# A change to a kernel

A Trainium2 kernel in raw Bass. Each change is traced through the code before it is run; then its result is given, and at the end why.

## The inputs

From the reference program:

~~~python
kernel_name = 'mk_xattn_ffn_d1_seqx_r4_0f6ec2'
~~~

The reference program's inputs, by name, type and shape:

~~~text
x: float32 [16, 256, 256]
ctx_1024: float32 [16, 256, 256]
L0_ffn_w_gate: float32 [704, 256]
L0_ffn_w_up: float32 [704, 256]
L0_ffn_w_down: float32 [256, 704]
~~~

## The kernel

This version passes the check below. Parts that the changes do not touch are left out, as marked.

~~~python
import concourse.bass as bass
from concourse import mybir
from contextlib import ExitStack
fp32 = mybir.dt.float32
bf16 = mybir.dt.bfloat16
int32 = mybir.dt.int32
ALU = mybir.AluOpType
ACT = mybir.ActivationFunctionType
AX = mybir.AxisListType
B, S, D = 16, 256, 256
H, DK = 16, 16
QT = S // 128
FI = 704
BLK = 16
TILES = B * QT
NT = 6
FH = FI // 2
HG = 4
NG = H // HG
EPS = 1e-5
PROD = 6 * DK
MAGIC, ONE, UP, TINY = 2.0 ** 22, 1 + 2.0 ** -21, 1 + 2.0 ** -23, 1e-12
WCOLS = 3 * NT * D
WS = WCOLS // B
LOTS = 8 + NT
ROWS = PROD + 2
RING = 4
CONSTS = 8
AHEAD = 24
LEAD = 3
class Step:
    def __init__(self, first, count, period, i=None):
        self.first, self.count, self.period, self.i = first, count, period, i
    def item(self, off):
        t = self.first + off
        return t if self.i is None else self.i * self.period + t
    def times(self, off, per, more=0):
        t = max(per * (self.first + off) + more, 0)
        return t if self.i is None else self.i * (self.period * per) + t
    def turn(self, off, ring, per=1):
        t = per * ((self.first + off) // ring + 1)
        return t if self.i is None else self.i * (self.period // ring * per) + t
    def slot(self, off, ring):
        return (self.first + off) % ring
    def has(self, off):
        return 0 <= self.first + off < self.count
def steps(eng, body, begin, start, turns, period, end, count):
    for t in range(begin, start):
        body(Step(t, count, period))
    with eng.Fori(0, turns) as i:
        for c in range(period):
            body(Step(start + c, count, period, i))
    for t in range(start + turns * period, end):
        body(Step(t, count, period))
def attention_steps(eng, body, start=1):
    steps(eng, body, -LEAD, start, (B - LEAD - 1) // RING, RING, B - 1, B)
def ffn_steps(eng, body):
    steps(eng, body, 0, 5, (TILES - 8) // 2, 2, TILES + 3, TILES)
def program(nc, x, ctx_in, wg_in, wu_in, wd_in, out):
    x_d = x.rearrange("b (q p) c -> p (b q) c", p=128)
    c_d = ctx_in.rearrange("b (q p) c -> p (b q) c", p=128)
    o_d = out.rearrange("b (q p) c -> p (b q) c", p=128)
    es = ExitStack()
    with es:
        def sb(name, shape, dt=fp32):
            return es.enter_context(nc.sbuf_tensor(name, shape, dt))
        def pb(name, shape, dt=fp32):
            return es.enter_context(nc.psum_tensor(name, shape, dt))
        def sem(name):
            return es.enter_context(nc.semaphore(name))
        X1 = sb("X1", [128, TILES * D])
        W = sb("W", [128, WCOLS])
        WN = [W[:, m * NT * D:(m + 1) * NT * D].rearrange("p (r c) -> p r c", c=D) for m in range(2)]
        WD = W[:, 2 * NT * D:].rearrange("p (r c) -> p r c", r=2)
        WC = sb("WC", [128, WS])
# ... lines 76 to 78 left out
        below = sb("below", [128, 1])
        mhalf, ones = sb("mhalf", [128, QT]), sb("ones", [128, (ROWS - PROD) * H * S // 128], bf16)
        C = [sb(f"C{r}", [128, QT, D]) for r in range(RING)]
        QN = sb("QN", [128, QT, 2, DK, H // 2])
        REST = sb("REST", [128, QT, 2, DK, H // 2])
        KB = [sb(f"KB{r}", [128, 3, QT, 2, DK, H // 2], bf16) for r in range(2)]
        QB = [sb(f"QB{r}", [128, 3, QT, 2, DK, H // 2], bf16) for r in range(2)]
        KP = [sb(f"KP{r}", [128, 3, 512], bf16) for r in range(2)]
        QP = [sb(f"QP{r}", [128, 3, 512], bf16) for r in range(2)]
        KS = [sb(f"KS{r}", [128, H, S], bf16) for r in range(RING)]
        QS = [sb(f"QS{r}", [128, H, S], bf16) for r in range(RING)]
        VA = [sb(f"VA{r}", [128, QT, H, 32]) for r in range(2)]
        P = [sb(f"P{r}", [128, HG, QT, S]) for r in range(2)]
        OT = [sb(f"OT{r}", [128, NG, S]) for r in range(2)]
        stats = sb("stats", [128, QT, 6])
        mv = sb("mv", [128, QT, 2])
        ve = [sb(f"ve{r}", [128, QT]) for r in range(2)]
        rstd = [sb(f"rstd{r}", [128, QT]) for r in range(2)]
        MF = [sb(f"MF{r}", [128, QT, H]) for r in range(2)]
        MP = [sb(f"MP{r}", [128, QT, 2, H], bf16) for r in range(2)]
        MT = [sb(f"MT{r}", [2 * H, S], bf16) for r in range(2)]
        rden = sb("rden", [128, H])
        onrm = [sb(f"onrm{q}", [128, H, DK]) for q in range(QT)]
        fstats, fmv = sb("fstats", [128, 6]), [sb(f"fmv{r}", [128, 2]) for r in range(2)]
        fve = [sb(f"fve{r}", [128, 1]) for r in range(2)]
        frstd = [sb(f"frstd{r}", [128, 1]) for r in range(2)]
        xmax, xscale, xinv = ([sb(f"{n}{r}", [128, D // BLK]) for r in range(2)] for n in ("xmax", "xscale", "xinv"))
        hmax, hscale, hinv = ([sb(f"{n}{r}", [128, FI // BLK]) for r in range(2)] for n in ("hmax", "hscale", "hinv"))
        def carve(stack, *widths):
            words, at, carved = stack[:, :, :].rearrange("p h t -> p (h t)").bitcast(fp32), 0, []
            for w in widths:
                carved.append(words[:, at:at + w])
                at += w
            return carved
        WTR = [carve(z, 2 * FI)[0].rearrange("p (k c) -> p k c", k=2) for z in (KS[0], QS[0])]
        WDT = carve(KS[1], NT * D)[0].rearrange("p (k c) -> p k c", c=D)
        XN0, XN1, XC0, XC1, XQ0, XQ1, XT0, XT1 = carve(QS[1], *[D] * 8)
        XN = [XN0, XN1]
        XC = [XC0, XC1]
        XQ = [XQ0, XQ1]
        XT = [z.rearrange("p (k c) -> p k c", k=2) for z in (XT0, XT1)]
        (HN0, HC0, SG0), (HN1, HC1, SG1) = (carve(z, FI, FI, FH) for z in (KS[2], QS[2]))
        HN = [HN0, HN1]
        HC = [HC0, HC1]
        SG = [SG0, SG1]
        (HQ0, HQ1, OB0), (HT0, HT1, OB1) = (carve(z, NT * 128, NT * 128, D) for z in (KS[3], QS[3]))
        HQ = [HQ0, HQ1]
        HT = [z.rearrange("p (k c) -> p k c", k=NT) for z in (HT0, HT1)]
        OB = [OB0, OB1]
        SC = [pb(f"SC{r}", [128, QT, S]) for r in range(3)]
        MX = [pb(f"MX{r}", [128, QT, S]) for r in range(2)]
        PV = pb("PV", [128, 2, S])
        T = pb("T", [128, 2, 512])
        TA, TB = T[:, 0, :], T[:, 1, :]
        TA16, TB16 = TA.bitcast(bf16), TB.bitcast(bf16)
        GP = [MX[0][:, :, :].rearrange("p q s -> p (q s)")[:, 0:FH], SC[0][:, :, :].rearrange("p q s -> p (q s)")[:, 0:FH]]
        UPP = [PV[:, :, :].rearrange("p q s -> p (q s)")[:, 0:FH], SC[1][:, :, :].rearrange("p q s -> p (q s)")[:, 0:FH]]
        DP = SC[2][:, 0, :]
        XP = MX[1][:, 0, :].rearrange("p (k c) -> p k c", k=2)
        HP = T[:, :, :].rearrange("p a (b c) -> p (a b) c", c=128)[:, 0:NT, :]
        loaded = [sem(f"loaded{r}") for r in range(RING)]
        stacked = [sem(f"stacked{r}") for r in range(RING)]
        m_stacked = [sem(f"m_stacked{r}") for r in range(2)]
        consts = sem("consts")
        ve_ready, rstd_ready, qn_ready = sem("ve_ready"), sem("rstd_ready"), sem("qn_ready")
        stats_seq, parts_seq = sem("stats_seq"), sem("parts_seq")
        k_tr, q_tr, m_tr, o_tr = sem("k_tr"), sem("q_tr"), sem("m_tr"), sem("o_tr")
        k_parts, q_parts = sem("k_parts"), sem("q_parts")
        k_out, q_out = sem("k_out"), sem("q_out")
        v_ready = sem("v_ready")
        mx_ready, mx_done = sem("mx_ready"), sem("mx_done")
        m_hi, m_parts, mt_ready = sem("m_hi"), sem("m_parts"), sem("mt_ready")
        sc_ready, exp_done = sem("sc_ready"), sem("exp_done")
        pv_done, pv_out = sem("pv_done"), sem("pv_out")
        o_den, o_norm, x1_ready = sem("o_den"), sem("o_norm"), sem("x1_ready")
        w_zeroed, w_loaded = sem("w_zeroed"), sem("w_loaded")
        w_seq, w_scaled, w_abs, w_c, w_grid, w_done = (sem(n) for n in
            ("w_seq", "w_scaled", "w_abs", "w_c", "w_grid", "w_done"))
        ones_ready, ones_out = sem("ones_ready"), sem("ones_out")
        w_tr, w_out = sem("w_tr"), sem("w_out")
        zeroed = sem("zeroed")
        h_abs, x_abs = sem("h_abs"), sem("x_abs")
        f_seq, fve_ready, frstd_ready = sem("f_seq"), sem("fve_ready"), sem("frstd_ready")
        x_seq, xc_ready, x_pool, xq_ready = sem("x_seq"), sem("xc_ready"), sem("x_pool"), sem("xq_ready")
        xp_ready, xt_ready, gu_ready, silu_done, h_done = (sem(n) for n in
            ("xp_ready", "xt_ready", "gu_ready", "silu_done", "h_done"))
        h_seq, hc_ready, h_pool, hq_ready = sem("h_seq"), sem("hc_ready"), sem("h_pool"), sem("hq_ready")
        hp_ready, ht_ready, down_ready, out_ready = (sem(n) for n in ("hp_ready", "ht_ready", "down_ready", "out_ready"))
        stored = [sem(f"stored{r}") for r in range(2)]
        passed = sem("passed")
        block = es.enter_context(nc.Block())
        def tiles(b):
            return bass.ds(b * (QT * D), QT * D)
        def gate(eng):
            eng.sem_inc(passed, 1)
        def by_parity(cols):
            return cols.rearrange("p (a e d) -> p e d a", e=2, d=DK)
        def tile(t):
            return X1[:, bass.ds(t * D, D)]
        def blocks(z):
            return z.rearrange("p (b k) -> p b k", k=BLK)
        def each(z):
            return z.unsqueeze(2).to_broadcast([128, z.shape[1], BLK])
        lots = []
        for m in range(2):
            for k in range(2):
                for a in range(2):
                    rs = range(3 * a, 3 * a + 3)
                    lots.append((WTR[m][:, k, 384 * a:min(FI, 384 * a + 384)],
                                 [WN[m][0:min(128, FI - 128 * r), r, 128 * k:128 * (k + 1)] for r in rs]))
        for c in range(NT):
            lots.append((WDT[:, c, :], [WD[:, r, 128 * c:128 * (c + 1)] for r in range(2)]))
        def w_bank(n):
            return MX[n % 2][:, :, :].rearrange("p q s -> p (q s)")
        def wslice(st, off):
            return W[:, bass.ds(st.item(off) * WS, WS)]
        @block.sync
        def _(sp):
            def load(b, r):
                sp.dma_start(X1[:, tiles(b)].rearrange("p (q c) -> p q c", q=QT),
                             x_d[:, bass.ds(b * QT, QT), :]).then_inc(loaded[r], 16)
                sp.dma_start(C[r][:, :, :], c_d[:, bass.ds(b * QT, QT), :]).then_inc(loaded[r], 16)
            def stack(dst, parts, order, r):
                for j, p in enumerate(order):
                    sp.dma_start(dst[DK * j:DK * (j + 1), :, :].rearrange("d h t -> d (h t)"),
                                 parts[:, p, :]).then_inc(stacked[r], 16)
# ... lines 205 to 218 left out
            def attention_step(st):
                if st.first >= 0 and st.has(RING):
                    sp.wait_ge(v_ready, st.times(0, 1, 1))
                    gate(sp)
                    load(st.item(RING), st.slot(RING, RING))
                if st.has(LEAD):
                    r = st.slot(LEAD, RING)
                    sp.wait_ge(k_out, st.times(LEAD, 3, 3))
                    gate(sp)
                    sp.wait_ge(sc_ready, st.times(0, H, 1))
                    gate(sp)
                    stack(KS[r], KP[st.slot(LEAD, 2)], (0, 1, 2, 0, 1, 0), r)
                if st.has(1):
                    sp.wait_ge(mt_ready, st.times(1, 1, 1))
                    gate(sp)
                    r = st.slot(1, 2)
                    sp.dma_start(QS[st.slot(1, RING)][PROD:ROWS, :, :].rearrange("d h t -> d (h t)"),
                                 MT[r][:, :]).then_inc(m_stacked[r], 16)
                if st.has(LEAD):
                    sp.wait_ge(q_out, st.times(LEAD, 3, 3))
                    gate(sp)
                    stack(QS[r_q(st)], QP[st.slot(LEAD, 2)], (0, 0, 0, 1, 1, 2), r_q(st))
            def r_q(st):
                return st.slot(LEAD, RING)
            def ffn_step(st):
                if st.has(-3):
                    r = st.slot(-3, 2)
                    sp.wait_ge(out_ready, st.times(-3, 1, 1))
                    gate(sp)
                    sp.dma_start(o_d[:, bass.ds(st.item(-3), 1), :].rearrange("p a c -> p (a c)"),
                                 OB[r][:, :]).then_inc(stored[r], 16)
            attention_steps(sp, attention_step, start=0)
            for t in (-3, -2):
                ffn_step(Step(t, TILES, 2))
            attention_step(Step(B - 1, B, RING))
            ffn_step(Step(-1, TILES, 2))
            attention_step(Step(B, B, RING))
            ffn_steps(sp, ffn_step)
            for r in range(2):
                sp.wait_ge(stored[r], 16 * (TILES // 2))
        @block.gpsimd
        def _(pool):
            nc.gpsimd.memset(WN[0][64:128, NT - 1, :], 0.0).then_inc(w_zeroed, 1)
            nc.gpsimd.memset(WN[1][64:128, NT - 1, :], 0.0).then_inc(w_zeroed, 1)
            pool.wait_ge(w_zeroed, 2)
            for r in range(2):
                nc.gpsimd.memset(WD[:, r, FI:], 0.0).then_inc(w_zeroed, 1)
            pool.wait_ge(w_zeroed, 4)
            nc.gpsimd.memset(ident[:, :], 0.0).then_inc(consts, 1)
            nc.gpsimd.memset(identb[:, :], 0.0).then_inc(consts, 1)
            pool.wait_ge(consts, 2)
            for m in (ident, identb):
                nc.gpsimd.affine_select(out=m[:, :], in_=m[:, :], compare_op=ALU.not_equal, fill=1.0,
                                        base=0, pattern=[[-1, 128]], channel_multiplier=1).then_inc(consts, 1)
            nc.gpsimd.memset(below[:, :], -MAGIC * ONE).then_inc(consts, 1)
            nc.gpsimd.memset(mhalf[:, :], -0.5).then_inc(consts, 1)
            for r, first in enumerate((sc_ready, o_tr)):
                nc.gpsimd.memset(VA[r][:, :, :, DK:DK + 1], 1.0).then_inc(first, 1)
            pool.wait_ge(sc_ready, 1)
            pool.wait_ge(o_tr, 1)
            for r in range(2):
                nc.gpsimd.memset(VA[r][:, :, :, DK + 1:32], 0.0).then_inc(consts, 1)
            pool.wait_ge(consts, CONSTS)
            def split(source, parts, seq, done, st):
                for q in range(QT):
                    nc.gpsimd.tensor_scalar(parts[:, 0, q, :, :, :], source(q), 1.0, 0.0,
                                            ALU.mult, ALU.add).then_inc(parts_seq, 1)
                pool.wait_ge(parts_seq, st.times(LEAD, 10, seq + 2))
                for q in range(QT):
                    nc.gpsimd.tensor_tensor(REST[:, q, :, :, :], source(q), parts[:, 0, q, :, :, :],
                                            ALU.subtract).then_inc(parts_seq, 1)
                rest = REST[:, :, :, :, :].rearrange("p q e d a -> p (q e d a)")
                second, third = (parts[:, n, :, :, :, :].rearrange("p q e d a -> p (q e d a)") for n in (1, 2))
                pool.wait_ge(parts_seq, st.times(LEAD, 10, seq + 4))
                gate(pool)
                nc.gpsimd.tensor_scalar(second, rest, 1.0, 0.0, ALU.mult, ALU.add).then_inc(parts_seq, 1)
                pool.wait_ge(parts_seq, st.times(LEAD, 10, seq + 5))
                nc.gpsimd.tensor_tensor(third, rest, second, ALU.subtract).then_inc(done, 1)
            def attention_step(st):
                if st.has(LEAD):
                    r, rc = st.slot(LEAD, 2), st.slot(LEAD, RING)
                    pool.wait_ge(loaded[rc], st.turn(LEAD, RING, 32))
                    pool.wait_ge(k_tr, st.times(LEAD - 2, 2, 2))
                    pool.wait_ge(q_parts, st.times(LEAD, 1))
                    gate(pool)
                    split(lambda q: by_parity(C[rc][:, q, :]), KB[r], 0, k_parts, st)
                    pool.wait_ge(ve_ready, st.times(LEAD, 1, 1))
                    nc.gpsimd.tensor_tensor(rstd[r][:, :], ve[r][:, :], mhalf[:, :], ALU.pow).then_inc(rstd_ready, 1)
                if st.has(1):
                    r, rc = st.slot(1, 2), st.slot(1, RING)
                    pool.wait_ge(loaded[rc], st.turn(1, RING, 32))
                    pool.wait_ge(pv_done, st.times(0, NG))
                    gate(pool)
                    nc.gpsimd.tensor_scalar(VA[r][:, :, :, 0:DK],
                                            C[rc][:, :, :].rearrange("p q (h d) -> p q h d", d=DK),
                                            1.0, 0.0, ALU.mult, ALU.add).then_inc(v_ready, 1)
                if st.has(LEAD):
                    r = st.slot(LEAD, 2)
                    pool.wait_ge(qn_ready, st.times(LEAD, QT, QT))
                    pool.wait_ge(q_tr, st.times(LEAD - 2, 2, 2))
                    pool.wait_ge(k_parts, st.times(LEAD, 1, 1))
                    gate(pool)
                    split(lambda q: QN[:, q, :, :, :], QB[r], 5, q_parts, st)
                if st.has(LEAD - 1):
                    ws = wslice(st, LEAD - 1)
                    pool.wait_ge(w_c, st.times(LEAD - 1, 1, 1))
                    gate(pool)
                    nc.gpsimd.tensor_tensor(ws, ws, WC[:, :], ALU.add).then_inc(w_grid, 1)
                    pool.wait_ge(w_grid, st.times(LEAD - 1, 2, 1))
                    gate(pool)
                    nc.gpsimd.tensor_tensor(ws, ws, WC[:, :], ALU.subtract).then_inc(w_grid, 1)
                    pool.wait_ge(w_grid, st.times(LEAD - 1, 2, 2))
                    gate(pool)
                    nc.gpsimd.tensor_tensor(blocks(ws), blocks(ws), each(wscale[st.slot(LEAD - 1, 2)][:, :]),
                                            ALU.mult).then_inc(w_done, 1)
                if st.has(LEAD):
                    ws = wslice(st, LEAD)
                    pool.wait_ge(w_seq, st.times(LEAD, 4, 4))
                    gate(pool)
                    nc.gpsimd.tensor_tensor(blocks(ws), blocks(ws), each(winv[:, :]), ALU.mult).then_inc(w_scaled, 1)
                if st.has(-1):
                    for q in range(QT):
                        xt = X1[:, bass.ds(st.item(-1) * (QT * D) + q * D, D)]
                        pool.wait_ge(o_norm, st.times(-1, QT, q + 1))
                        nc.gpsimd.tensor_tensor(xt, xt, onrm[q][:, :, :].rearrange("p h d -> p (h d)"),
                                                ALU.add).then_inc(x1_ready, 1)
            def grid(z, c, sem_, wait_sem, st, off):
                pool.wait_ge(wait_sem, st.times(off, 1, 1))
                nc.gpsimd.tensor_tensor(z, z, c, ALU.add).then_inc(sem_, 1)
                pool.wait_ge(sem_, st.times(off, 2, 1))
                nc.gpsimd.tensor_tensor(z, z, c, ALU.subtract).then_inc(sem_, 1)
            def ffn_step(st):
                if st.has(-1) and st.first < TILES:
                    r = st.slot(-1, 2)
                    grid(HN[r][:, :], HC[r][:, :], h_pool, hc_ready, st, -1)
                if st.has(2):
                    r = st.slot(2, 2)
                    grid(XN[r][:, :], XC[r][:, :], x_pool, xc_ready, st, 2)
                    pool.wait_ge(x_pool, st.times(2, 2, 2))
                    pool.wait_ge(xp_ready, st.times(1, 1))
                    nc.gpsimd.tensor_tensor(blocks(XQ[r][:, :]), blocks(XN[r][:, :]), each(xscale[r][:, :]),
                                            ALU.mult).then_inc(xq_ready, 1)
                if st.has(3):
                    r = st.slot(3, 2)
                    pool.wait_ge(fve_ready, st.times(3, 1, 1))
                    nc.gpsimd.tensor_tensor(frstd[r][:, :], fve[r][:, :], mhalf[:, 0:1], ALU.pow).then_inc(frstd_ready, 1)
            attention_steps(pool, attention_step)
            for t in (-3, -2):
                ffn_step(Step(t, TILES, 2))
            attention_step(Step(B - 1, B, RING))
            ffn_step(Step(-1, TILES, 2))
            attention_step(Step(B, B, RING))
            pool.wait_ge(sc_ready, B * H + 1)
            for r in range(2):
                nc.gpsimd.memset(HQ[r][:, FI:], 0.0).then_inc(zeroed, 1)
            ffn_steps(pool, ffn_step)
        @block.scalar
        def _(act):
            def part_out(parts, n, tr, out_sem, st):
                rs = st.slot(LEAD - 2, RING)
                act.wait_ge(tr, st.times(LEAD, 2, 1 + n // 2))
                if n == 0 and st.first + LEAD >= 2:
                    act.wait_ge(stacked[rs], st.turn(LEAD - 2, RING, 192))
                nc.scalar.activation(parts[:, n, :], (TA16[:, 0:512], TA16[:, 512:], TB16[:, 0:512])[n],
                                     ACT.Copy).then_inc(out_sem, 1)
            def exp(st, g, j):
                if not st.has(0):
                    return
                h = HG * g + j
                act.wait_ge(sc_ready, st.times(0, H, h + 2))
                if j == 0:
                    act.wait_ge(pv_done, st.times(0, NG, g - 1))
                nc.scalar.activation(P[g % 2][:, j, :, :], SC[h % 3][:, :, :], ACT.Exp,
                                     scale=0.25).then_inc(exp_done, 1)
            def evacuate(st, off, half):
                r = st.slot(off, 2)
                act.wait_ge(pv_done, st.times(off, NG, 2 * half + 2))
                if half == 0:
                    act.wait_ge(o_tr, st.times(off - 1, 2, 1))
                nc.scalar.activation(OT[r][:, 2 * half:2 * half + 2, :], PV[:, :, :], ACT.Copy).then_inc(pv_out, 1)
            def attention_step(st):
                for g in range(NG):
                    for j in range(HG):
                        exp(st, g, j)
                        if (g, j) == (0, 1) and st.has(LEAD - 1):
                            act.wait_ge(w_scaled, st.times(LEAD - 1, 1, 1))
                            act.wait_ge(w_grid, st.times(LEAD - 1, 2))
                            nc.scalar.activation(WC[:, :], wslice(st, LEAD - 1), ACT.Abs, scale=MAGIC).then_inc(w_abs, 1)
                        if (g, j) == (1, 0) and st.has(LEAD):
                            part_out(KP[st.slot(LEAD, 2)], 0, k_tr, k_out, st)
                        if (g, j) == (1, 2) and st.has(LEAD):
                            part_out(KP[st.slot(LEAD, 2)], 1, k_tr, k_out, st)
                        if (g, j) == (1, 0) and st.has(LEAD):
                            part_out(KP[st.slot(LEAD, 2)], 2, k_tr, k_out, st)
                        if (g, j) == (0, 2) and st.has(-1):
                            evacuate(st, -1, 1)
                        if (g, j) == (2, 3) and st.has(0):
                            evacuate(st, 0, 0)
                        if (g, j) == (3, 1) and st.has(LEAD):
                            part_out(QP[st.slot(LEAD, 2)], 0, q_tr, q_out, st)
                        if (g, j) == (3, 3) and st.has(LEAD):
                            part_out(QP[st.slot(LEAD, 2)], 1, q_tr, q_out, st)
                        if (g, j) == (3, 3) and st.has(LEAD):
                            part_out(QP[st.slot(LEAD, 2)], 2, q_tr, q_out, st)
            def silu(st, a):
                act.wait_ge(gu_ready, st.times(0, 4, 2 * a + 1))
                act.wait_ge(h_done, st.times(-1, 2, a + 1))
                nc.scalar.activation(SG[a][:, :], GP[a], ACT.Silu).then_inc(silu_done, 1)
            def ffn_step(st):
                if st.has(0):
                    silu(st, 0)
                if st.has(-1) and st.first < TILES:
                    r = st.slot(-1, 2)
                    act.wait_ge(h_abs, st.times(-1, 2, 1))
                    nc.scalar.activation(HC[r][:, :], HC[r][:, :], ACT.Relu, bias=below[:, :]).then_inc(h_abs, 1)
                    act.wait_ge(h_abs, st.times(-1, 2, 2))
                    nc.scalar.activation(HC[r][:, :], HC[r][:, :], ACT.Copy, bias=MAGIC * ONE).then_inc(hc_ready, 1)
                if st.has(-2):
                    r = st.slot(-2, 2)
                    act.wait_ge(hp_ready, st.times(-2, 1, 1))
                    act.wait_ge(down_ready, st.times(-3, 1))
                    nc.scalar.activation(HT[r][:, :, :], HP, ACT.Copy).then_inc(ht_ready, 1)
                if st.has(1):
                    r = st.slot(1, 2)
                    act.wait_ge(xp_ready, st.times(1, 1, 1))
                    act.wait_ge(gu_ready, st.times(0, 4))
                    nc.scalar.activation(XT[r][:, :, :], XP, ACT.Copy).then_inc(xt_ready, 1)
                if st.has(2):
                    r = st.slot(2, 2)
                    act.wait_ge(x_seq, st.times(2, 6, 6))
                    nc.scalar.activation(XC[r][:, :], XN[r][:, :], ACT.Abs, scale=MAGIC).then_inc(x_abs, 1)
                if st.has(0):
                    silu(st, 1)
                    r = st.slot(0, 2)
                    act.wait_ge(h_seq, st.times(0, 5, 5))
                    nc.scalar.activation(HC[r][:, :], HN[r][:, :], ACT.Abs, scale=MAGIC).then_inc(h_abs, 1)
            attention_steps(act, attention_step)
            for t in (-3, -2):
                ffn_step(Step(t, TILES, 2))
            attention_step(Step(B - 1, B, RING))
            attention_step(Step(B, B, RING))
            ffn_step(Step(-1, TILES, 2))
            ffn_steps(act, ffn_step)
        @block.vector
        def _(dve):
            nc.vector.memset(ones[:, :], 1.0).then_inc(ones_ready, 1)
            def maximum(st, g, j):
                off, h = divmod(HG * g + j + AHEAD, H)
                if not st.has(off):
                    return
                dve.wait_ge(mx_ready, st.times(off, H, h + 1))
                nc.vector.tensor_reduce(MF[st.slot(off, 2)][:, :, h:h + 1], MX[h % 2][:, :, :], AX.X, ALU.max,
                                        negate=True).then_inc(mx_done, 1)
            def statistics(st):
                b, rc = st.item(LEAD), st.slot(LEAD, RING)
                dve.wait_ge(loaded[rc], st.turn(LEAD, RING, 32))
                for q in range(QT):
                    nc.vector.bn_stats(stats[:, q, :], X1[:, bass.ds(b * (QT * D) + q * D, D)]).then_inc(stats_seq, 1)
            def aggregate(st):
                for q in range(QT):
                    dve.wait_ge(stats_seq, st.times(LEAD, 4, 2))
                    gate(dve)
                    nc.vector.bn_aggr(mv[:, q, :], stats[:, q, :]).then_inc(stats_seq, 1)
            def variance(st):
                dve.wait_ge(stats_seq, st.times(LEAD, 4, 4))
                nc.vector.tensor_scalar(ve[st.slot(LEAD, 2)][:, :], mv[:, :, 1], EPS, None, ALU.add).then_inc(ve_ready, 1)
            def normalise(st, q):
                r, b = st.slot(LEAD, 2), st.item(LEAD)
                dve.wait_ge(rstd_ready, st.times(LEAD, 1, 1))
                dve.wait_ge(q_parts, st.times(LEAD, 1))
                nc.vector.tensor_scalar(QN[:, q, :, :, :],
                                        by_parity(X1[:, bass.ds(b * (QT * D) + q * D, D)]),
                                        mv[:, q, 0:1], rstd[r][:, q:q + 1],
                                        ALU.subtract, ALU.mult).then_inc(qn_ready, 1)
            def maxima_high(st):
                r = st.slot(1, 2)
                dve.wait_ge(mx_done, st.times(1, H, H))
                nc.vector.tensor_copy(MP[r][:, :, 0, :], MF[r][:, :, :]).then_inc(m_hi, 1)
            def maxima_low(st):
                r = st.slot(1, 2)
                dve.wait_ge(m_hi, st.times(1, 1, 1))
                nc.vector.tensor_tensor(MP[r][:, :, 1, :], MF[r][:, :, :], MP[r][:, :, 0, :],
                                        ALU.subtract).then_inc(m_parts, 1)
            def maxima_out(st):
                r = st.slot(1, 2)
                dve.wait_ge(m_tr, st.times(1, 1, 1))
                if st.first + 1 >= 2:
                    dve.wait_ge(m_stacked[r], st.turn(-1, 2, 16))
                nc.vector.tensor_copy(MT[r][:, :], TB16[0:2 * H, 0:S]).then_inc(mt_ready, 1)
            heads = TA.rearrange("p (h c) -> p h c", c=32)
            def denominators(st, q):
                dve.wait_ge(o_tr, st.times(-1, 2, q + 2))
                nc.vector.reciprocal(rden[:, :], heads[:, :, DK]).then_inc(o_den, 1)
            def output(st, q):
                dve.wait_ge(x1_ready, st.times(-2, QT, q + 1))
                dve.wait_ge(o_den, st.times(-1, 2, q + 1))
                nc.vector.tensor_tensor(onrm[q][:, :, :], heads[:, :, 0:DK],
                                        rden[:, :].unsqueeze(2).to_broadcast([128, H, DK]),
                                        ALU.mult).then_inc(o_norm, 1)
            def limits(amax, scale, inv, sem_, per, first, st, off):
                dve.wait_ge(sem_, st.times(off, per, first))
                nc.vector.tensor_scalar(scale, amax, 1 / 6, TINY, ALU.mult, ALU.max).then_inc(sem_, 1)
                nc.vector.tensor_scalar(inv, amax, UP / 6, TINY * UP, ALU.mult, ALU.max).then_inc(sem_, 1)
            def invert(inv, sem_, per, first, st, off):
                dve.wait_ge(sem_, st.times(off, per, first + 2))
                nc.vector.reciprocal(inv, inv).then_inc(sem_, 1)
            def scales(amax, scale, inv, sem_, per, first, st, off):
                limits(amax, scale, inv, sem_, per, first, st, off)
                invert(inv, sem_, per, first, st, off)
                dve.wait_ge(sem_, st.times(off, per, first + 3))
            def weight_maxima(st):
                if st.first == -LEAD:
                    dve.wait_ge(w_loaded, 80)
                dve.wait_ge(w_scaled, st.times(LEAD, 1))
                nc.vector.tensor_reduce(wmax[:, :], blocks(wslice(st, LEAD)), AX.X, ALU.max,
                                        apply_absolute_value=True).then_inc(w_seq, 1)
            def weight_limits(st):
                limits(wmax[:, :], wscale[st.slot(LEAD, 2)][:, :], winv[:, :], w_seq, 4, 1, st, LEAD)
            def weight_inverses(st):
                invert(winv[:, :], w_seq, 4, 1, st, LEAD)
            def round_weights(st):
                dve.wait_ge(w_abs, st.times(LEAD - 1, 1, 1))
                nc.vector.tensor_scalar(WC[:, :], WC[:, :], MAGIC * ONE, None, ALU.max).then_inc(w_c, 1)
            def weights_out(n):
                dve.wait_ge(w_tr, n + 1)
                dst = lots[n][0]
                nc.vector.tensor_copy(dst, w_bank(n)[:, 0:dst.shape[1]]).then_inc(w_out, 1)
            def attention_step(st):
                for g in range(NG):
                    for j in range(HG):
                        maximum(st, g, j)
                        if (g, j) == (0, 1) and st.has(LEAD):
                            statistics(st)
                        if (g, j) == (0, 1) and st.has(LEAD):
                            aggregate(st)
                        if (g, j) == (0, 2) and st.has(LEAD):
                            variance(st)
                        if (g, j) == (1, 1) and st.has(LEAD):
                            weight_maxima(st)
                        if (g, j) == (1, 2) and st.has(LEAD):
                            weight_limits(st)
                        if (g, j) == (2, 3) and st.has(LEAD):
                            weight_inverses(st)
                        if (g, j) == (1, 0) and st.has(LEAD):
                            normalise(st, 0)
                        if (g, j) == (1, 0) and st.has(LEAD):
                            normalise(st, 1)
                        if (g, j) == (2, 0) and st.has(1):
                            maxima_high(st)
                        if (g, j) == (2, 0) and st.has(1):
                            maxima_low(st)
                        if (g, j) == (2, 0) and st.has(-1):
                            denominators(st, 0)
                        if (g, j) == (2, 1) and st.has(-1):
                            output(st, 0)
                        if (g, j) == (2, 2) and st.has(1):
                            maxima_out(st)
                        if (g, j) == (2, 2) and st.has(-1):
                            denominators(st, 1)
                        if (g, j) == (2, 2) and st.has(-1):
                            output(st, 1)
                        if (g, j) == (1, 3) and st.has(LEAD - 1):
                            round_weights(st)
                        if st.first == B - 1 and HG * g + j < LOTS:
                            weights_out(HG * g + j)
            def inner(st, a):
                dve.wait_ge(gu_ready, st.times(0, 4, 2 * a + 2))
                dve.wait_ge(silu_done, st.times(0, 2, a + 1))
                dve.wait_ge(hq_ready, st.times(-1, 1))
                nc.vector.tensor_tensor(HN[st.slot(0, 2)][:, a * FH:(a + 1) * FH], UPP[a], SG[a][:, :],
                                        ALU.mult).then_inc(h_done, 1)
            def result(st):
                r = st.slot(-3, 2)
                dve.wait_ge(down_ready, st.times(-3, 1, 1))
                if st.first - 3 >= 2:
                    dve.wait_ge(stored[r], st.turn(-5, 2, 16))
                nc.vector.tensor_tensor(OB[r][:, :], DP, tile(st.item(-3)), ALU.add).then_inc(out_ready, 1)
            def ffn_step(st):
                r, rs = st.slot(2, 2), st.slot(3, 2)
                if st.has(2):
                    dve.wait_ge(frstd_ready, st.times(2, 1, 1))
                    dve.wait_ge(xq_ready, st.times(1, 1))
                    nc.vector.tensor_scalar(XN[r][:, :], tile(st.item(2)), fmv[r][:, 0:1], frstd[r][:, 0:1],
                                            ALU.subtract, ALU.mult).then_inc(x_seq, 1)
                if st.has(-3):
                    result(st)
                if st.has(2):
                    dve.wait_ge(x_seq, st.times(2, 6, 1))
                    nc.vector.tensor_reduce(xmax[r][:, :], blocks(XN[r][:, :]), AX.X, ALU.max,
                                            apply_absolute_value=True).then_inc(x_seq, 1)
                if st.has(3):
                    dve.wait_ge(x1_ready, st.times(3, 1, 1))
                    gate(dve)
                    nc.vector.bn_stats(fstats[:, :], tile(st.item(3))).then_inc(f_seq, 1)
                if st.has(2):
                    limits(xmax[r][:, :], xscale[r][:, :], xinv[r][:, :], x_seq, 6, 2, st, 2)
                if st.has(0):
                    inner(st, 0)
                if st.has(3):
                    dve.wait_ge(f_seq, st.times(3, 2, 1))
                    gate(dve)
                    nc.vector.bn_aggr(fmv[rs][:, :], fstats[:, :]).then_inc(f_seq, 1)
                if st.has(2):
                    invert(xinv[r][:, :], x_seq, 6, 2, st, 2)
                if st.has(3):
                    dve.wait_ge(f_seq, st.times(3, 2, 2))
                    nc.vector.tensor_scalar(fve[rs][:, :], fmv[rs][:, 1:2], EPS, None, ALU.add).then_inc(fve_ready, 1)
                if st.has(2):
                    dve.wait_ge(x_seq, st.times(2, 6, 5))
                    nc.vector.tensor_tensor(blocks(XN[r][:, :]), blocks(XN[r][:, :]), each(xinv[r][:, :]),
                                            ALU.mult).then_inc(x_seq, 1)
                if st.has(0):
                    inner(st, 1)
                if st.has(2):
                    dve.wait_ge(x_abs, st.times(2, 1, 1))
                    nc.vector.tensor_scalar(XC[r][:, :], XC[r][:, :], MAGIC * ONE, None, ALU.max).then_inc(xc_ready, 1)
                if st.has(0):
                    r = st.slot(0, 2)
                    dve.wait_ge(h_done, st.times(0, 2, 2))
                    nc.vector.tensor_reduce(hmax[r][:, :], blocks(HN[r][:, :]), AX.X, ALU.max,
                                            apply_absolute_value=True).then_inc(h_seq, 1)
                    scales(hmax[r][:, :], hscale[r][:, :], hinv[r][:, :], h_seq, 5, 1, st, 0)
                    nc.vector.tensor_tensor(blocks(HN[r][:, :]), blocks(HN[r][:, :]), each(hinv[r][:, :]),
                                            ALU.mult).then_inc(h_seq, 1)
                if st.first == TILES:
                    r = st.slot(-1, 2)
                    dve.wait_ge(h_abs, st.times(-1, 2, 1))
                    nc.vector.tensor_scalar(HC[r][:, :], HC[r][:, :], MAGIC * ONE, None, ALU.max).then_inc(hc_ready, 1)
                    dve.wait_ge(hc_ready, st.times(-1, 1, 1))
                    nc.vector.tensor_tensor(HN[r][:, :], HN[r][:, :], HC[r][:, :], ALU.add).then_inc(h_pool, 1)
                    dve.wait_ge(h_pool, st.times(-1, 2, 1))
                    nc.vector.tensor_tensor(HN[r][:, :], HN[r][:, :], HC[r][:, :], ALU.subtract).then_inc(h_pool, 1)
                if st.has(-1):
# ... lines 652 to 654 left out
                    nc.vector.tensor_tensor(blocks(HQ[r][:, 0:FI]), blocks(HN[r][:, :]), each(hscale[r][:, :]),
                                            ALU.mult).then_inc(hq_ready, 1)
            attention_steps(dve, attention_step)
            for t in (-3, -2):
                ffn_step(Step(t, TILES, 2))
            attention_step(Step(B - 1, B, RING))
            ffn_step(Step(-1, TILES, 2))
            attention_step(Step(B, B, RING))
            ffn_steps(dve, ffn_step)
        @block.tensor
        def _(pe):
            def transpose_part(src, n, bank):
                for e in range(2):
                    for q in range(QT):
                        at = 512 * (n % 2) + e * S + q * 128
                        last = nc.tensor.transpose(bank[:, at:at + 128],
                                                   src[:, n, q, e, :, :].rearrange("p d a -> p (d a)"),
                                                   identb[:, :])
                return last
            def keys(st, bank):
                src = KB[st.slot(LEAD, 2)]
                if bank == 0:
                    pe.wait_ge(k_parts, st.times(LEAD, 1, 1))
                    pe.wait_ge(q_out, st.times(LEAD, 3))
                    transpose_part(src, 0, TA16)
                    transpose_part(src, 1, TA16).then_inc(k_tr, 1)
                else:
                    pe.wait_ge(q_out, st.times(LEAD, 3))
                    transpose_part(src, 2, TB16).then_inc(k_tr, 1)
# ... lines 684 to 695 left out
            def maxima(st):
                pe.wait_ge(m_parts, st.times(1, 1, 1))
                if st.has(LEAD):
                    pe.wait_ge(k_out, st.times(LEAD, 3, 3))
                else:
                    pe.wait_ge(q_out, 3 * B)
                    pe.wait_ge(mt_ready, st.times(1, 1))
                for q in range(QT):
                    last = nc.tensor.transpose(TB16[0:2 * H, q * 128:(q + 1) * 128],
                                               MP[st.slot(1, 2)][:, q, :, :].rearrange("p a h -> p (a h)"), identb[:, :])
                last.then_inc(m_tr, 1)
# ... lines 707 to 717 left out
            def scores(st, g, j):
# ... lines 719 to 721 left out
                if h == 0:
                    pe.wait_ge(m_stacked[st.slot(0, 2)], st.turn(0, 2, 16))
                pe.wait_ge(exp_done, st.times(0, H, h - 2 if h > 2 else (0, -2, -1)[h]))
                for k in range(QT):
# ... lines 726 to 728 left out
            def max_scores(st, g, j):
# ... lines 730 to 733 left out
                if h == 0:
                    pe.wait_ge(stacked[r], st.turn(off, RING, 192))
                pe.wait_ge(mx_done, st.times(off, H, h - 1))
                for q in range(QT):
# ... lines 738 to 756 left out
            def transpose_weights(n):
                if n == 0:
                    pe.wait_ge(w_done, B)
                    pe.wait_ge(mx_done, B * H)
                if n >= 2:
                    pe.wait_ge(w_out, n - 1)
                for j, src in enumerate(lots[n][1]):
                    rows = src.shape[0]
                    last = nc.tensor.transpose(w_bank(n)[:, 128 * j:128 * j + rows], src, ident[0:rows, 0:rows])
                last.then_inc(w_tr, 1)
            def attention_step(st):
                for g in range(NG):
                    for j in range(HG):
                        scores(st, g, j)
                        max_scores(st, g, j)
                        if (g, j) == (1, 1) and st.has(LEAD):
                            keys(st, 0)
                        if (g, j) == (1, 1) and st.has(LEAD):
                            keys(st, 1)
                        if (g, j) == (2, 0) and st.has(-1):
                            outputs(st, 0)
                        if (g, j) == (2, 2) and st.has(1):
                            maxima(st)
                        if (g, j) == (2, 3) and st.has(-1):
                            outputs(st, 1)
                        if (g, j) == (3, 0) and st.has(LEAD):
                            queries(st, 0)
                        if (g, j) == (3, 2) and st.has(LEAD):
                            queries(st, 1)
                        if st.first == B - 1 and HG * g + j < LOTS:
                            transpose_weights(HG * g + j)
                        if j == 1:
                            values(st, g, 0)
                        if j == 3:
                            values(st, g, 1)
            def inner(st, a, m):
                if m == 0:
                    if a == 0:
                        pe.wait_ge(xt_ready, st.times(0, 1, 1))
                    pe.wait_ge(h_done, st.times(-1, 2, a + 1))
                for k in range(2):
                    last = nc.tensor.matmul((GP, UPP)[m][a], XT[st.slot(0, 2)][:, k, :],
                                            WTR[m][:, k, a * FH:(a + 1) * FH], start=(k == 0), stop=(k == 1))
                last.then_inc(gu_ready, 1)
            def ffn_step(st):
                if st.has(0):
                    inner(st, 0, 0)
                    inner(st, 0, 1)
                if st.has(1):
                    r = st.slot(1, 2)
                    pe.wait_ge(xq_ready, st.times(1, 1, 1))
                    pe.wait_ge(xt_ready, st.times(0, 1, 1))
                    for k in range(2):
                        last = nc.tensor.transpose(XP[:, k, :], XQ[r][:, 128 * k:128 * (k + 1)], ident[:, :])
                    last.then_inc(xp_ready, 1)
                if st.has(0):
                    inner(st, 1, 0)
                if st.has(-2):
                    r = st.slot(-2, 2)
                    pe.wait_ge(hq_ready, st.times(-2, 1, 1))
                    if st.first == 2:
                        pe.wait_ge(zeroed, 2)
                    pe.wait_ge(ht_ready, st.times(-2, 1))
                    for c in range(NT):
                        last = nc.tensor.transpose(HP[:, c, :], HQ[r][:, 128 * c:128 * (c + 1)], ident[:, :])
                    last.then_inc(hp_ready, 1)
                if st.has(0):
                    inner(st, 1, 1)
                if st.has(-2):
                    r = st.slot(-2, 2)
                    pe.wait_ge(ht_ready, st.times(-2, 1, 1))
                    pe.wait_ge(out_ready, st.times(-2, 1))
                    for c in range(NT):
                        last = nc.tensor.matmul(DP, HT[r][:, c, :], WDT[:, c, :], start=(c == 0), stop=(c == NT - 1))
                    last.then_inc(down_ready, 1)
# ... lines 832 to 841 left out
_INS = ["x", "ctx_1024", "L0_ffn_w_gate", "L0_ffn_w_up", "L0_ffn_w_down"]
def kernel(**inputs):
# ... lines 844 to 848 left out
    for name in _INS:
        a = np.ascontiguousarray(inputs[name])
        arrays[f"in_{name}"] = a
        args.append(nc.dram_tensor(f"in_{name}", a.shape, mybir.dt.from_np(a.dtype), kind="ExternalInput").ap())
    args.append(nc.dram_tensor("out_0", (B, S, D), fp32, kind="ExternalOutput").ap())
# ... lines 854 to 857 left out
~~~

## The check

Each version is built for the chip and then run in the instruction-level simulator with its race detector on. The run must end, and the outputs must be finite and agree with the reference within bounds. A version can fail by a data race, a semaphore race, a deadlock, NaN or inf, wrong values, a read of memory that it has not written, or a refusal by the build. The simulator fills memory that was never written with NaN and refuses most reads of bytes that still belong to an earlier tile.

## Change 1, to the kernel above

~~~diff
--- before.py
+++ after.py
@@ -99,9 +99,8 @@
         MT = [sb(f"MT{r}", [2 * H, S], bf16) for r in range(2)]
         rden = sb("rden", [128, H])
         onrm = [sb(f"onrm{q}", [128, H, DK]) for q in range(QT)]
-        fstats, fmv = sb("fstats", [128, 6]), [sb(f"fmv{r}", [128, 2]) for r in range(2)]
-        fve = [sb(f"fve{r}", [128, 1]) for r in range(2)]
-        frstd = [sb(f"frstd{r}", [128, 1]) for r in range(2)]
+        fstats, fve = sb("fstats", [128, QT, 6]), [sb(f"fve{r}", [128, QT]) for r in range(2)]
+        fmv, frstd = sb("fmv", [128, TILES, 2]), sb("frstd", [128, TILES])
         xmax, xscale, xinv = ([sb(f"{n}{r}", [128, D // BLK]) for r in range(2)] for n in ("xmax", "xscale", "xinv"))
         hmax, hscale, hinv = ([sb(f"{n}{r}", [128, FI // BLK]) for r in range(2)] for n in ("hmax", "hscale", "hinv"))
         def carve(stack, *widths):
@@ -294,6 +293,11 @@
                 nc.gpsimd.tensor_scalar(second, rest, 1.0, 0.0, ALU.mult, ALU.add).then_inc(parts_seq, 1)
                 pool.wait_ge(parts_seq, st.times(LEAD, 10, seq + 5))
                 nc.gpsimd.tensor_tensor(third, rest, second, ALU.subtract).then_inc(done, 1)
+            def root_of_variance(st):
+                pool.wait_ge(fve_ready, st.times(-2, 1, 1))
+                gate(pool)
+                nc.gpsimd.tensor_tensor(frstd[:, bass.ds(st.item(-2) * QT, QT)], fve[st.slot(-2, 2)][:, :],
+                                        mhalf[:, :], ALU.pow).then_inc(frstd_ready, 1)
             def attention_step(st):
                 if st.has(LEAD):
                     r, rc = st.slot(LEAD, 2), st.slot(LEAD, RING)
@@ -336,6 +340,8 @@
                     pool.wait_ge(w_seq, st.times(LEAD, 4, 4))
                     gate(pool)
                     nc.gpsimd.tensor_tensor(blocks(ws), blocks(ws), each(winv[:, :]), ALU.mult).then_inc(w_scaled, 1)
+                if st.has(-2):
+                    root_of_variance(st)
                 if st.has(-1):
                     for q in range(QT):
                         xt = X1[:, bass.ds(st.item(-1) * (QT * D) + q * D, D)]
@@ -358,10 +364,8 @@
                     pool.wait_ge(xp_ready, st.times(1, 1))
                     nc.gpsimd.tensor_tensor(blocks(XQ[r][:, :]), blocks(XN[r][:, :]), each(xscale[r][:, :]),
                                             ALU.mult).then_inc(xq_ready, 1)
-                if st.has(3):
-                    r = st.slot(3, 2)
-                    pool.wait_ge(fve_ready, st.times(3, 1, 1))
-                    nc.gpsimd.tensor_tensor(frstd[r][:, :], fve[r][:, :], mhalf[:, 0:1], ALU.pow).then_inc(frstd_ready, 1)
+                if st.first == 1:
+                    root_of_variance(Step(B + 1, B, RING))
             attention_steps(pool, attention_step)
             for t in (-3, -2):
                 ffn_step(Step(t, TILES, 2))
@@ -543,6 +547,23 @@
                 dve.wait_ge(w_tr, n + 1)
                 dst = lots[n][0]
                 nc.vector.tensor_copy(dst, w_bank(n)[:, 0:dst.shape[1]]).then_inc(w_out, 1)
+            def result_statistics(st):
+                b = st.item(-2)
+                dve.wait_ge(x1_ready, st.times(-2, QT, QT))
+                for q in range(QT):
+                    gate(dve)
+                    nc.vector.bn_stats(fstats[:, q, :], X1[:, bass.ds(b * (QT * D) + q * D, D)]).then_inc(f_seq, 1)
+            def result_variance(st):
+                b = st.item(-2)
+                dve.wait_ge(f_seq, st.times(-2, 4, 2))
+                for q in range(QT):
+                    gate(dve)
+                    nc.vector.bn_aggr(fmv[:, bass.ds(b * QT + q, 1), :].rearrange("p a c -> p (a c)"),
+                                      fstats[:, q, :]).then_inc(f_seq, 1)
+                dve.wait_ge(f_seq, st.times(-2, 4, 4))
+                nc.vector.tensor_scalar(fve[st.slot(-2, 2)][:, :],
+                                        fmv[:, bass.ds(b * QT, QT), 1:2].rearrange("p q a -> p (q a)"),
+                                        EPS, None, ALU.add).then_inc(fve_ready, 1)
             def attention_step(st):
                 for g in range(NG):
                     for j in range(HG):
@@ -577,6 +598,10 @@
                             denominators(st, 1)
                         if (g, j) == (2, 2) and st.has(-1):
                             output(st, 1)
+                        if (g, j) == (3, 0) and st.has(-2):
+                            result_statistics(st)
+                        if (g, j) == (3, 1) and st.has(-2):
+                            result_variance(st)
                         if (g, j) == (1, 3) and st.has(LEAD - 1):
                             round_weights(st)
                         if st.first == B - 1 and HG * g + j < LOTS:
@@ -594,11 +619,17 @@
                     dve.wait_ge(stored[r], st.turn(-5, 2, 16))
                 nc.vector.tensor_tensor(OB[r][:, :], DP, tile(st.item(-3)), ALU.add).then_inc(out_ready, 1)
             def ffn_step(st):
-                r, rs = st.slot(2, 2), st.slot(3, 2)
+                r = st.slot(2, 2)
+                if st.first == 1:
+                    result_statistics(Step(B + 1, B, RING))
+                    result_variance(Step(B + 1, B, RING))
                 if st.has(2):
-                    dve.wait_ge(frstd_ready, st.times(2, 1, 1))
+                    dve.wait_ge(frstd_ready, st.turn(2, 2))
                     dve.wait_ge(xq_ready, st.times(1, 1))
-                    nc.vector.tensor_scalar(XN[r][:, :], tile(st.item(2)), fmv[r][:, 0:1], frstd[r][:, 0:1],
+                    t = st.item(2)
+                    nc.vector.tensor_scalar(XN[r][:, :], tile(t),
+                                            fmv[:, bass.ds(t, 1), 0:1].rearrange("p a c -> p (a c)"),
+                                            frstd[:, bass.ds(t, 1)],
                                             ALU.subtract, ALU.mult).then_inc(x_seq, 1)
                 if st.has(-3):
                     result(st)
@@ -606,23 +637,12 @@
                     dve.wait_ge(x_seq, st.times(2, 6, 1))
                     nc.vector.tensor_reduce(xmax[r][:, :], blocks(XN[r][:, :]), AX.X, ALU.max,
                                             apply_absolute_value=True).then_inc(x_seq, 1)
-                if st.has(3):
-                    dve.wait_ge(x1_ready, st.times(3, 1, 1))
-                    gate(dve)
-                    nc.vector.bn_stats(fstats[:, :], tile(st.item(3))).then_inc(f_seq, 1)
                 if st.has(2):
                     limits(xmax[r][:, :], xscale[r][:, :], xinv[r][:, :], x_seq, 6, 2, st, 2)
                 if st.has(0):
                     inner(st, 0)
-                if st.has(3):
-                    dve.wait_ge(f_seq, st.times(3, 2, 1))
-                    gate(dve)
-                    nc.vector.bn_aggr(fmv[rs][:, :], fstats[:, :]).then_inc(f_seq, 1)
                 if st.has(2):
                     invert(xinv[r][:, :], x_seq, 6, 2, st, 2)
-                if st.has(3):
-                    dve.wait_ge(f_seq, st.times(3, 2, 2))
-                    nc.vector.tensor_scalar(fve[rs][:, :], fmv[rs][:, 1:2], EPS, None, ALU.add).then_inc(fve_ready, 1)
                 if st.has(2):
                     dve.wait_ge(x_seq, st.times(2, 6, 5))
                     nc.vector.tensor_tensor(blocks(XN[r][:, :]), blocks(XN[r][:, :]), each(xinv[r][:, :]),
~~~

### Trace

**Step 1. The diff, hunk by hunk.**
- Allocation: `fstats` becomes [128, QT, 6], `fve` becomes two slots of [128, QT], and `fmv` and `frstd` become single tensors indexed by tile (TILES = 32).
- GpSimd, new `root_of_variance(st)`: waits `fve_ready`, gates, writes two columns of `frstd`, increments `frstd_ready`.
- GpSimd `attention_step`: calls it under `if st.has(-2)`, before the `has(-1)` addition into X1.
- GpSimd `ffn_step`: the per-tile pow is removed, and `if st.first == 1` calls it with `Step(B + 1, B, RING)`.
- Vector: new `result_statistics` and `result_variance`, using `x1_ready`, `f_seq` and `fve_ready`.
- Vector `attention_step`: calls them at (3, 0) and (3, 1) under `st.has(-2)`.
- Vector `ffn_step`: the `first == 1` calls are added, the `frstd_ready` wait becomes `st.turn(2, 2)`, mean and rstd are read by tile, and the three `has(3)` blocks go.

**Step 2. Consumer count.** Does `dve.wait_ge(frstd_ready, st.turn(2, 2))` ask for the right value? `turn` gives (first + 2) // 2 + 1, plus i * (2 // 2). Tile 0 (first = -2) asks 1. In the loop of `ffn_steps`, start is 5: first = 5 stands for tile 7 + 2i and asks 4 + i, and first = 6 stands for tile 8 + 2i and asks 5 + i. Batch t // 2 is increment t // 2 + 1, so the count matches, provided that every batch from 0 to 15 makes its increment. Which batches do so is the next matter.

**Step 3. Which steps call the new producers?** `attention_steps` with the default start = 1 runs `steps(eng, body, -LEAD, 1, (16 - 3 - 1) // 4, 4, 15, 16)`. The static steps are -3 to 0. A `Fori` of 3 turns follows with first = 1, 2, 3, 4 and a register i, standing for steps 1–4, 5–8 and 9–12. Then come static 13 and 14, and by hand 15 and 16.

The guard is `return 0 <= self.first + off < self.count`. It reads `first` only and never i, so it is decided once when the body is emitted, for all three turns.

- c = 0, first = 1: `has(-2)` tests 0 <= -1, which is false. The call is absent from the body for steps 1, 5 and 9.
- c = 1, first = 2: 0, true; steps 2, 6, 10 give batches 0, 4, 8.
- c = 2, first = 3: true; batches 1, 5, 9.
- c = 3, first = 4: true; batches 2, 6, 10.
- Steps 13, 14, 15, 16 give batches 11, 12, 13, 14.
- `Step(B + 1, B, RING)` has item(-2) = 15, so batch 15.

Leaving it out at step 1 is right, since batch -1 does not exist. At steps 5 and 9 it drops batches 3 and 7. The older `has(-1)` code does not lose anything this way, because first = 1 gives 0 there and is true.

Do the calls change `start`? On Vector, `attention_steps(dve, attention_step)` stands unchanged, and on GpSimd `attention_steps(pool, attention_step)` does too. No hunk alters `start=1` in the definition. Batches 3 and 7 are therefore missing on both engines.

**Step 4. What the waits expect after the gap, on Vector.** `result_statistics` increments `f_seq` twice and `result_variance` twice more, four per batch. Its first wait is `dve.wait_ge(f_seq, st.times(-2, 4, 2))`.

- Step 2 (first 2, i = 0): max(4 * 0 + 2, 0) = 2. The two `bn_stats` bring 2, so it is met; then 4 is asked and the two `bn_aggr` bring 4.
- Step 3: 6 asked, 4 + 2 = 6. Met; it ends at 8.
- Step 4: 10 asked, met; it ends at 12.
- Step 5: nothing runs; `f_seq` stays at 12.
- Step 6 (first 2, i = 1): 2 + 1 * (4 * 4) = 18 asked. The two `bn_stats` bring 12 + 2 = 14.

Can anything else raise `f_seq`? The former `has(3)` increments in `ffn_step` are removed. The remaining increments are in the two new functions, which Vector alone runs in its own order, and the next ones come after this wait. So 14 < 18 for ever: Vector stops in step 6 at (3, 1).

Does Vector reach that point? The prior wait in the new functions is `x1_ready` at `times(-2, QT, QT)`, which at first = 2, i = 1 is 2 + 8 = 10. GpSimd adds batch 4 in its step 5 under `has(-1)`, bringing the total to 2 * 5 = 10. GpSimd's step 5 has no `root_of_variance` in it, so it does not block there. Vector gets through to the failing wait.

**Step 5. The same gap on GpSimd.** In step 6 it waits `fve_ready` at `times(-2, 1, 1)` = 1 + 4 = 5, while batches 0, 1 and 2 have given 3. It stops as well, and batch 5 of X1 is never added. Both engines are stuck independently of any race in timing.

**Step 6. Could an earlier fault come first, in steps 2 to 4?** Is there a cycle at step 2? GpSimd waits for `fve_ready` 1 before adding batch 1. Vector's statistics for batch 0 need `x1_ready` 2, given in GpSimd's step 1, and Vector's `output` at (2, 1) asks only batch 0's addition. Nothing there needs batch 1, so the cycle does not exist.

Is `fstats` overwritten while read? Batch b + 1's `bn_stats` follows the wait for `f_seq` at 4 per batch, which the preceding `bn_aggr` increments raise. That is ordered.

Is `fve` reused too early? Batch 2 rewrites slot 0 at step 4, after `x1_ready` reaches 6 in GpSimd's step 3. Batch 0's pow sits ahead in GpSimd's queue at step 2, and `ve_ready`/`rstd_ready` run between them. No overlap shows.

**Step 7. Operands.** `frstd[:, bass.ds(...)]`, `fve` and `mhalf` are all [128, 2] SBUF operands on GpSimd, legal there. The `fmv` column view takes `"p q a -> p (q a)"` with a of size 1; that grouping is an ordinary strided pattern of two elements, step 2. Whether the builder objects to it is not shown by any line. Space shrinks or grows by a few hundred bytes per partition, so no sum is needed.

**Step 8. Left-out lines.** Parts of `queries`, `outputs`, `scores`, `max_scores`, `values`, the Vector `ffn_step` and `kernel` are not printed. None of Vector's can add to the `f_seq` value before Vector's step-6 wait on that queue, since Vector's attention lines are printed; that none of the others does is likely.

**Step 9. Weighing.** The certain fault is the compile-time `has(-2)` at first = 1 inside a loop that starts at 1: batches 3 and 7 produce nothing while the `times` counts still include them. Vector is expected to wait for 18 with 14 present, and GpSimd for 5 with 3 present, on every schedule. Less likely is a builder refusal of the size-one grouping, which would come earlier. The forecast is a hang.

Verdict before the run: it deadlocks (chance of passing: 3 in 100).

### Result

The version deadlocked.

~~~text
DeadlockException: Deadlock detected!
simulate(): machine quiescent with 14 timeline(s) still parked — deadlock:
  Core 0: DVE waits for an instruction of its own.
  The program has branches, so an instruction said to be still to come may never run.
  Core 0: DVE is stuck at I-2691 (EventSemaphore, just before kernel.py:561): f_seq (Sem152) is 14 and must be >= 18. DVE I-2669 (BNStats, kernel.py:555) adds 1 on each pass of its loop, and DVE is stuck in that loop at I-2691; 31 more instructions would add to it.
  Core 0: ACT is stuck at I-1579 (Activation, kernel.py:395): sc_ready (Sem130) is 114 and must be >= 115. PE I-4170 (Matmult, kernel.py:746) adds 1 on each pass of its loop, and PE is stuck in that loop at I-4700; 111 more instructions would add to it.
  Core 0: PL is stuck at I-798 (EventSemaphore, just before kernel.py:299): fve_ready (Sem153) is 3 and must be >= 5. DVE I-2714 (TensorScalarPtr, kernel.py:564) adds 1 on each pass of its loop, and DVE is stuck in that loo
~~~

## Trying a fix

Steps 3 to 5 found this fault: `has(-2)` is false at first = 1, so batches 3 and 7 are absent. DVE therefore holds `f_seq` 14 against 18 and PL `fve_ready` 3 against 5. The ACT line is a consequence, and the message is cut inside PL's line.

~~~diff
--- before.py
+++ after.py
@@ -54,5 +54,5 @@
         body(Step(t, count, period))
 def attention_steps(eng, body, start=1):
-    steps(eng, body, -LEAD, start, (B - LEAD - 1) // RING, RING, B - 1, B)
+    steps(eng, body, -LEAD, start, (B - LEAD - start) // RING, RING, B - 1, B)
 def ffn_steps(eng, body):
     steps(eng, body, 0, 5, (TILES - 8) // 2, 2, TILES + 3, TILES)
@@ -367,5 +367,5 @@
                 if st.first == 1:
                     root_of_variance(Step(B + 1, B, RING))
-            attention_steps(pool, attention_step)
+            attention_steps(pool, attention_step, start=2)
             for t in (-3, -2):
                 ffn_step(Step(t, TILES, 2))
@@ -675,5 +675,5 @@
                     nc.vector.tensor_tensor(blocks(HQ[r][:, 0:FI]), blocks(HN[r][:, :]), each(hscale[r][:, :]),
                                             ALU.mult).then_inc(hq_ready, 1)
-            attention_steps(dve, attention_step)
+            attention_steps(dve, attention_step, start=2)
             for t in (-3, -2):
                 ffn_step(Step(t, TILES, 2))
~~~

With start = 2 each loop copy passes `has(-2)`, so batches 0 to 15 each give four to `f_seq` and one to `fve_ready`. Three turns would carry step 13 into the loop with `has(LEAD)` true, for batch 16; the new formula gives two turns, steps 2 to 9, then static 10 to 14. Starts 0 and 1 keep three turns. A race hidden in later batches or in the feed-forward part is the remaining risk, and a modest one. Chance of passing: 86 in 100.

The patched version passed the check.

The run confirms that the fault is cured, and the check found no second one behind it; the patched version was not run on a chip. The whole change is kept. Given up are rolled copies on GpSimd and Vector: steps 1 and 10 to 12 become static. The two `start=2` hunks and the turn count were tested only together. Calling the ACT line a consequence rests partly on left-out Tensor lines.

## Why change 1 failed

`has` tests `self.first + off` and ignores the loop register, so its answer at emission holds for every turn; `times` does use the register. The rule comes from the code. Before the change, the lowest offset guarded in the printed lines of the attention loops that start at 1 was -1, which is true at first = 1. A chip would stop too: the missing increments are not in the program, and the debugging page lists unsatisfiable semaphore waits as a cause of hangs.

The trace in hindsight. The forecast of a hang was right, and steps 3 to 5 decided it.

Step 6 is right that `ve_ready`/`rstd_ready` run between batch 0's pow and the reuse of `fve` slot 0. GpSimd issues batch 6's pow in step 3, after batch 0's, and Vector waits for its `rstd_ready` (7) in step 3's `normalise`, before it rewrites the slot in step 4. The Trainium skill's TensorE page calls GpSimd strict FIFO on each Q7 core, so that increment implies that batch 0's pow has finished.

Step 7's doubt is settled: the failing version was built and run, so the size-one grouping of `fmv` was accepted. Step 8 was right to set the left-out lines aside: the message shows `f_seq` at exactly the 14 that the printed lines give.

To carry over. When a guarded producer with a new offset is added to a rolled loop, evaluate the guard at each static `first` of the loop body: one false there drops the call on every turn, while waits scaled by the loop register still count it, and one true there emits the call on every turn.
